# A change to a kernel

A Trainium2 kernel in raw Bass. Each change is traced through the code before it is run; then its result is given, and at the end why.

## The inputs

From the reference program:

~~~python
kernel_name = 'mk_decoder_preln_d2_seqx_r8_96b17c'
~~~

The reference program's inputs, by name, type and shape:

~~~text
x: float32 [4, 512, 128]
ctx_1024: float32 [4, 32, 128]
mask_1xSxS2_ff0: float32 [1, 512, 32]
mask_BxS2_bf0: bool [4, 32]
L0_attn_W_in: float32 [128, 4096]
L0_attn_b_in: float32 [4096]
L0_attn_W_out: float32 [1024, 128]
L0_attn_b_out: float32 [128]
L0_xattn_kernel_q: float32 [1, 1, 128, 128]
L0_xattn_kernel_k: float32 [1, 1, 128, 128]
L0_xattn_kernel_v: float32 [1, 1, 128, 128]
L0_xattn_bias_q: float32 [128]
L0_xattn_bias_k: float32 [128]
L0_xattn_bias_v: float32 [128]
L0_ffn_q_w: float32 [128, 128]
L0_ffn_q_b: float32 [128]
L0_ffn_k_w: float32 [128, 64]
L0_ffn_k_b: float32 [64]
L0_ffn_v_w: float32 [128, 64]
L0_ffn_v_b: float32 [64]
L0_ffn_o_w: float32 [128, 128]
L0_ffn_o_b: float32 [128]
L0_ffn_router_w: float32 [128, 8]
L0_ffn_router_b: float32 [8]
L0_ffn_w1: float32 [8, 128, 256]
L0_ffn_b1: float32 [8, 256]
L0_ffn_w2: float32 [8, 256, 128]
L0_ffn_b2: float32 [8, 128]
L1_attn_wq: float32 [128, 1024]
L1_attn_wk: float32 [128, 1024]
L1_attn_wv: float32 [128, 1024]
L1_attn_wo: float32 [1024, 128]
L1_attn_q_norm_w: float32 [1024]
L1_attn_k_norm_w: float32 [1024]
L1_xattn_Wq: float32 [128, 128]
L1_xattn_bq: float32 [128]
L1_xattn_Wkv: float32 [128, 256]
L1_xattn_bkv: float32 [256]
L1_xattn_Wout: float32 [128, 128]
L1_xattn_bout: float32 [128]
L1_ffn_w_gate: float32 [352, 128]
L1_ffn_w_up: float32 [352, 128]
L1_ffn_w_down: float32 [128, 352]
~~~

## The kernel

This version passes the check below. Parts that the changes do not touch are left out, as marked.

~~~python
from contextlib import ExitStack
import numpy as np
import concourse.bass as bass
from concourse import mybir
P = 128
B = 4
S = 512
QT = S // P
CK = 32
BANK = 512
BANKS = 8
H0, E0 = 16, 64
PAIRS = H0 // 2
UNITS = B * PAIRS
EPS0 = 1e-4
HC, KPH, HDC = 16, 4, 8
GROUPS = HC // 4
NE, FE = 8, 256
HD1 = 8
WINDOW = 16
NEG = -1e9
TILES1 = [(0, 128, 0, 0), (128, 112, 112, 1), (240, 112, 224, 1), (352, 112, 336, 1), (464, 48, 384, 2)]
HX, DX = 16, 8
FI = 352
FCH = [(0, 128), (128, 128), (256, 96)]
BLK = 16
ALU = mybir.AluOpType
ACT = mybir.ActivationFunctionType
AX = mybir.AxisListType
# ... lines 30 to 33 left out
def constant_columns():
# ... lines 35 to 37 left out
    half = part // E0
    cols["pairsum"] = (half[:, None] == half[None, :]).astype(np.float32)
    cols["ones"] = np.ones((P, P))
    row, head = part % 32, part // 32
# ... lines 42 to 44 left out
    for name, which in (("q", q_part), ("k", k_part)):
        cols[f"{name}_less_high"] = -(which >= 1).astype(np.float32)[:, None]
        cols[f"{name}_less_mid"] = -(which == 2).astype(np.float32)[:, None]
    cols["head_rows"] = (head[:, None] == np.arange(4)[None, :]).astype(np.float32)
    cols["eps_w"] = np.full((P, 1), EPS0)
    cols["eps_ln"] = np.full((P, 1), 1e-5)
    cols["eps_rms"] = np.full((P, 1), 1e-6)
    cols["xhead"] = (part[:, None] // DX == np.arange(HX)[None, :]).astype(np.float32)
    vmask = np.zeros((P, 4, P))
    for g in range(4):
        vmask[:, g, :] = (part[None, :] // DX == (4 * g + head)[:, None])
    cols["vhead"] = vmask.reshape(P, -1)
    cols["turn"] = np.tile(np.arange(NE, 0, -1)[None, :], (P, 1))
    return cols
def window_bias():
    slopes = (2.0 ** (-8.0 / HD1)) ** np.arange(HD1)
    out = np.zeros((3, P, HD1, P), np.float32)
    for kind, off in enumerate((0, 16, 80)):
        rel = np.arange(P)[None, :] - off - np.arange(P)[:, None]
        for h in range(HD1):
            out[kind, :, h, :] = np.where((rel > 0) | (rel < -WINDOW), NEG, slopes[h] * rel)
    return out.transpose(1, 0, 2, 3).reshape(P, -1)
def constant_places():
    at, places = 0, {}
    for name, a in constant_columns().items():
        places[name] = (at, a.shape[1])
        at += a.shape[1]
    return places, at
def psum_jobs():
    jobs = [(("tb", i), 1, [("bias_cols", i + 1)]) for i in range(2)]
    jobs += [(("ln", 0, b), 1, [("xt_ready", b + 1)]) for b in range(B)]
    def project(u):
        return [(("K", u), 1, [("k_sb", 2 * u + 2)]),
                (("QA", u), 1, [("mq_scaled", 2 * u + 1), ("mq_squared", 2 * u + 1)]),
                (("QB", u), 1, [("mq_scaled", 2 * u + 2), ("mq_squared", 2 * u + 2)]),
                (("V", u), 1, [("v_sb", u + 1)]),
                (("G", u), 1, [("g_sb", u + 1)])]
    def key_norms(u):
        return [(("k2", u), 1, [("k2_sb", u + 1)])]
    def weighted_values(u):
        return [(("PV", u), 1, [("h_done", u + 1)]), (("RS", u), 1, [("rs_log", u + 1)])]
    jobs += project(0) + key_norms(0)
    for u in range(UNITS):
        jobs += [(("S", u, c), 1, [("guarded", 8 * u + c + 1)]) for c in range(8)]
        if u >= 1:
            jobs += weighted_values(u - 1)
        if u + 1 < UNITS:
            jobs += project(u + 1) + key_norms(u + 1)
        if u >= 2 and (u - 2) % PAIRS == PAIRS - 1:
            jobs += [(("out0", (u - 2) // PAIRS), 1, [("x_new", (u - 2) // PAIRS + 1)])]
    jobs += weighted_values(UNITS - 1) + [(("out0", B - 1), 1, [("x_new", B)])]
    jobs += [(("xmask", 0), 1, [("mask_sb", 1)]), (("ctxT", 0), 1, [("ctxT_sb", 1)]),
             (("xk", 0), 1, [("xk_sb", 1)]), (("xv", 0), 1, [("xv_sum", 1)])]
# ... lines 98 to 105 left out
    jobs += stage_f_jobs()
    return jobs
def stage_c_jobs():
    jobs = [(("tb", 2), 1, [("expand_cols", 1)])]
    def prepare(w):
        value = [(("cV", w // GROUPS), 1, [("c_v", w // GROUPS + 1)])] if w % GROUPS == 0 else []
        return value + [(("cQ", w), 1, [("c_high", 2 * w + 1)]), (("cK", w), 1, [("c_high", 2 * w + 2)])]
    def maxima(w, i):
        return [(("cS", w, i), 2, [("c_max", 8 * w + i + 1)])]
    def turned_max(w):
        return [(("cM", w), 1, [("c_qm", w + 1)])]
    def back(w):
        b, g = divmod(w, GROUPS)
        return [(("cA", w), 1, [("c_ao", w + 1)])] + (
            [(("cT", b), 1, [("c_aot", b + 1)]), (("cO", b), 1, [("c_mla", b + 1)])] if g == GROUPS - 1 else [])
# ... lines 121 to 155 left out
    def start(n):
        b, ti = divmod(n, len(TILES1))
        out = []
        if ti == 0:
            for h in range(HD1):
                out += [(("dQ", b, h), 1, [("d_q", HD1 * b + h + 1)]), (("dK", b, h), 1, [("d_k", HD1 * b + h + 1)])]
            if b + 1 < B:
                out += [(("yt", b + 1, m), 1, [("xqk", 2 * (b + 1) + m + 1)]) for m in range(2)]
        return out + [(("dS", n), 2, [("d_biased", n + 1)]), (("dV", n), 2, [("d_v", n + 1)])]
    def finish(n):
        out = [(("dY", n), 2, [("d_y", n + 1)])]
        b, ti = divmod(n, len(TILES1))
        return out + ([(("out1", b), 1, [("x_new", 3 * B + b + 1)])] if ti == len(TILES1) - 1 else [])
# ... lines 169 to 195 left out
    def start(n):
        return [(("fG", n), 1, [("f_silu", n + 1)]), (("fU", n), 1, [("f_h", n + 1)])]
# ... lines 198 to 205 left out
def place_jobs(jobs):
    pos = 0
    fulls, user, placed = [0] * BANKS, [[]] * BANKS, {}
    for key, size, read in jobs:
# ... lines 210 to 218 left out
        pos += size
    return placed
def decoder_kernel(nc, a, out, stop=6):
    places, n_consts = constant_places()
    placed = place_jobs(psum_jobs())
    with ExitStack() as ctx:
        def sb(name, shape, dt=F32):
            return ctx.enter_context(nc.sbuf_tensor(name, shape, dt))
        sems = {}
        def sem(name):
            if name not in sems:
                sems[name] = ctx.enter_context(nc.semaphore(name))
            return sems[name]
        PS = ctx.enter_context(nc.psum_tensor("PS", [P, BANKS, BANK], F32))
        full_sem = [ctx.enter_context(nc.semaphore(f"bank_full{k}")) for k in range(BANKS)]
        def bank(key):
            k, size = placed[key][:2]
            return PS[:, k, :] if size == 1 else PS[:, k:k + size, :]
        def full(eng, key):
            k, _, value, _ = placed[key]
            eng.wait_ge(full_sem[k], value)
        C = sb("consts_sb", [P, n_consts])
        def const(name):
            at, n = places[name]
            return C[:, at:at + n]
        ident = const("ident")
        identb = sb("identb", [P, P], BF16)
        X = sb("X", [P, B, QT, P])
        Y = sb("Y", [P, B, QT, P])
        XT = sb("XT", [P, B, S])
        STAT = sb("STAT", [P, B, QT, 6])
        MV = sb("MV", [P, B, QT, 2])
        RSTD = sb("RSTD", [P, B, 2, QT])
        BROW = sb("BROW", [64, P])
        NROW = sb("NROW", [64, P])
        BT0 = sb("BT0", [P, 64])
        BN = sb("BN", [P, 64])
        NCOL = {}
        n = 0
        for name, rows in (("L0_xattn_bias_q", 1), ("L0_xattn_bias_k", 1), ("L0_ffn_o_b", 1),
                           ("L0_ffn_b1", 16), ("L1_attn_q_norm_w", 8), ("L1_attn_k_norm_w", 8),
                           ("L1_xattn_bq", 1), ("L1_xattn_bkv", 2)):
            NCOL[name] = n
            n += rows
        WQ = sb("WQ", [P, H0, 2, E0])
        WKVG = sb("WKVG", [P, 3, H0, E0])
        Wout = sb("Wout", [P, PAIRS, P])
        BV = sb("BV", [P, H0, E0])
        Bout = sb("Bout", [P, P])
        XK = sb("XK", [P, 3, P])
        BXV = sb("BXV", [P, P])
        CTX = sb("CTX", [P, P])
        CTXT = sb("CTXT", [P, P])
        QW = sb("QW", [P, P])
        KW = sb("KW", [P, HC * KPH])
        VW = sb("VW", [P, HC * KPH])
        BVC = sb("BVC", [P, HC * KPH])
        OW = sb("OW", [P, P])
        RW = sb("RW", [P, NE])
        RB = sb("RB", [P, NE])
# ... lines 279 to 281 left out
        QKROW = sb("QKROW", [1, 2 * GROUPS, P])
        BQK = sb("BQK", [P, 2 * GROUPS])
        ARENA = sb("ARENA", [P, 27900])
        def carve(at, shape, dt=F32):
            n = int(np.prod(shape))
            words = n if dt == F32 else n // 2
            t = ARENA[:, at:at + words]
            if dt != F32:
                t = t.bitcast(dt)
            if len(shape) > 1:
                names = "abcd"[:len(shape)]
                t = t.rearrange(f"p ({' '.join(names)}) -> p {' '.join(names)}",
                                **{c: s for c, s in zip(names, shape)})
            return t, at + words
# ... lines 296 to 298 left out
        SK, at = carve(at, [2, S])
        KSQ, at = carve(at, [S])
        VA, at = carve(at, [3, QT, P])
        GA, at = carve(at, [3, S])
# ... lines 303 to 308 left out
        MSK = sb("MSK", [P, QT, P])
# ... lines 310 to 331 left out
        PT_SLOTS = 12
# ... lines 333 to 337 left out
        RT = []
# ... lines 339 to 350 left out
        GM = flat_kvg[:, 2048:2304].rearrange("p (m d) -> p m d", m=2)
# ... lines 352 to 366 left out
        WT = [SM.rearrange("p a h q -> p (a h q)")[:, i * 1024:(i + 1) * 1024].rearrange("p (c d) -> p c d", c=8) for i in range(2)]
        ZY = YM
        flat_w1 = W1[:].rearrange("p e f -> p (e f)")
        flat_w2 = W2[:].rearrange("p e c d -> p (e c d)")
        EW, FW = {}, {}
# ... lines 372 to 380 left out
        MB = sb("MB", [P, B, CK])
        SIGN = sb("SIGN", [P, 1], U32)
# ... lines 383 to 432 left out
            def prepare(w):
                b, g = divmod(w, GROUPS)
                if g == 0:
                    pe.wait_ge(sem("xt_ready"), 2 * B + b + 1)
                    o = begin(("cV", b))
                    for kt in range(QT):
                        mm = pe.matmul(o[:, kt * 64:kt * 64 + 64], XT[:, b, kt * P:(kt + 1) * P], VW[:],
                                       start=True, stop=True)
                    done(mm, ("cV", b))
                for side, key in enumerate(("cQ", "cK")):
                    o = begin((key, w))
                    done(pe.matmul(o, WX[:, side, g, :], XT[:, b], start=True, stop=True), (key, w))
            def maxima(w, i):
                t, jp = divmod(i, 2)
                if i == 0:
                    pe.wait_ge(sem("c_qs"), w + 1)
                    pe.wait_ge(sem("c_km"), w + 1)
                o = begin(("cS", w, i))
                for j in range(2):
                    mm = pe.matmul(o[:, j, :], QS[:, w % 2, t * P:(t + 1) * P], KM[:, w % 2, 2 * jp + j, :],
                                   start=True, stop=True)
                done(mm, ("cS", w, i))
            def turned_max(w):
                pe.wait_ge(sem("c_tmx"), w + 1)
                o = begin(("cM", w)).bitcast(BF16)
                for t in range(QT):
                    mm = pe.transpose(o[:, t * P:(t + 1) * P], TMX[:, w % 2, t, :], identb[:])
                done(mm, ("cM", w))
            def shifted(w, i):
                kp, j = divmod(i, 4)
                if i == 0:
                    pe.wait_ge(sem("c_qm"), w + 1)
                o = begin(("cP", w, i))
                for k in range(2):
                    kt = 2 * kp + k
                    mm = pe.matmul(o[:, k, :], KM[:, w % 2, j, kt * P:(kt + 1) * P], QS[:, w % 2, :],
                                   start=True, stop=True)
                done(mm, ("cP", w, i))
            def values(w):
                b, g = divmod(w, GROUPS)
                pe.wait_ge(sem("c_v"), b + 1)
                o = begin(("cV4", w))
                for kt in range(QT):
                    for j in range(4):
                        n = 8 * w + 4 * (kt // 2) + j
                        pe.wait_ge(sem("c_exp"), n + 1)
                        mm = pe.matmul(o[32 * j:32 * j + 32, :], VC[:, b % 2, kt, 4 * g + j, :],
                                       PT[:, n % PT_SLOTS, kt % 2, :], start=kt == 0, stop=kt == QT - 1)
                done(mm, ("cV4", w))
# ... lines 482 to 531 left out
            def up(i):
                b, e = divmod(i, NE)
                for c in range(2):
                    o = begin(("h1", i, c))
                    done(pe.matmul(o, W1[:, e, c * P:(c + 1) * P], XT[:, b], start=True, stop=True), ("h1", i, c))
# ... lines 537 to 554 left out
        def scalar_c(act):
            last = B * GROUPS - 1
            def prepare(w):
                g = w % GROUPS
                for side, key in enumerate(("cQ", "cK")):
                    full(act, (key, w))
                    if w:
                        act.wait_ge(sem("c_qs" if side == 0 else "c_km"), w)
                    c = side * GROUPS + g
                    act.activation(V32[:, side], bank((key, w)), ACT.Identity,
                                   bias=BQK[:, c:c + 1]).then_inc(sem("c_v32"), 1)
                    act.activation(HI[:, side], bank((key, w)), ACT.Identity,
                                   bias=BQK[:, c:c + 1]).then_inc(sem("c_high"), 1)
            def out_copy(w):
                full(act, ("cV4", w))
                if w >= 2:
                    full(act, ("cA", w - 2))
                act.copy(AOS[:, w % 2], bank(("cV4", w))).then_inc(sem("c_aos"), 1)
            def back(w):
                b, g = divmod(w, GROUPS)
                if g == GROUPS - 1:
                    full(act, ("cT", b))
                    act.copy(AOT[0:64, :], bank(("cT", b))[0:64, :]).then_inc(sem("c_aot"), 1)
                    full(act, ("cO", b))
                    c = NCOL["L0_ffn_o_b"]
                    act.activation(XT[:, b], bank(("cO", b)), ACT.Identity, bias=BN[:, c:c + 1]).then_inc(sem("c_mla"), 1)
            act.wait_ge(sem("expand_cols"), 1)
            prepare(0)
# ... lines 583 to 608 left out
        def vector_c(dve, link):
# ... lines 610 to 624 left out
            def prepare(w):
                b, g = divmod(w, GROUPS)
                if g == 0:
                    full(dve, ("cV", b))
                    for kt in range(QT):
                        ins = dve.tensor_tensor(VC[:, b % 2, kt, :, 0:KPH],
                                                bank(("cV", b))[:, kt * 64:kt * 64 + 64].rearrange("p (h c) -> p h c", c=KPH),
                                                BVC.rearrange("p (h c) -> p h c", c=KPH), ALU.add)
                    ins.then_inc(sem("c_v"), 1)
                for side, name in enumerate("qk"):
                    dve.wait_ge(sem("c_high"), 2 * w + side + 1)
# ... lines 636 to 641 left out
                    if side == 0:
                        ins.then_inc(sem("c_qs"), 1)
                    else:
                        link(ins)
                for j in range(4):
                    ins = dve.tensor_scalar(KM[:, w % 2, j], KST, const("head_rows")[:, j:j + 1], None, ALU.mult)
                ins.then_inc(sem("c_km"), 1)
            def maxima(w):
                for i in range(8):
                    t, jp = divmod(i, 2)
                    full(dve, ("cS", w, i))
                    dve.tensor_reduce(NMX[:, w % 2, t, 2 * jp:2 * jp + 2], bank(("cS", w, i)), AX.X, ALU.max,
                                      negate=True).then_inc(sem("c_max"), 1)
            def split_maxima(w):
                dve.wait_ge(sem("c_max"), 8 * w + 8)
                part = [TMX[:, w % 2].rearrange("p t (j r) -> p t j r", r=32)[:, :, :, 24 + k] for k in range(3)]
                link(dve.tensor_copy(part[0], NMX[:, w % 2]))
                link(dve.tensor_tensor(RMX, NMX[:, w % 2], part[0], ALU.subtract))
                link(dve.tensor_copy(part[1], RMX))
                dve.tensor_tensor(part[2], RMX, part[1], ALU.subtract).then_inc(sem("c_tmx"), 1)
            def add_maxima(w):
                full(dve, ("cM", w))
                dve.wait_ge(sem("c_qs"), w + 1)
                dve.tensor_tensor(QS[:, w % 2], QS[:, w % 2], bank(("cM", w)).bitcast(BF16)[:, 0:S],
                                  ALU.add).then_inc(sem("c_qm"), 1)
            def back(w):
                b, g = divmod(w, GROUPS)
                full(dve, ("cA", w))
                if w:
                    dve.wait_ge(sem("c_ao"), w)
                o = bank(("cA", w)).rearrange("p (t j r) -> p t j r", t=QT, j=4)
                link(dve.reciprocal(RCP, o[:, :, :, KPH]))
                for t in range(QT):
                    ins = dve.tensor_tensor(
                        AOTOK[:, b % 2, t, g * 16:g * 16 + 16].rearrange("p (j c) -> p j c", c=KPH), o[:, t, :, 0:KPH],
                        RCP[:, t, :].unsqueeze(2).to_broadcast([P, 4, KPH]), ALU.mult)
                ins.then_inc(sem("c_ao"), 1)
            prepare(0)
            maxima(0)
# ... lines 681 to 707 left out
            def largest(p, one_hot):
                link(dve.tensor_reduce(RS1[3], p, AX.X, ALU.max))
                link(dve.tensor_tensor(EQ, p, bc(RS1[3]), ALU.is_equal))
                link(dve.tensor_tensor(RT[10], EQ, turn, ALU.mult))
                link(dve.tensor_reduce(RS1[4], RT[10], AX.X, ALU.max))
                link(dve.tensor_tensor(one_hot, RT[10], bc(RS1[4]), ALU.is_equal))
# ... lines 714 to 742 left out
        def pool_c(pool):
            for b in range(B):
                pool.wait_ge(sem("ln_y"), 2 * B + b + 1)
                pool.tensor_tensor(X[:, b], X[:, b], Y[:, b], ALU.add).then_inc(sem("xy"), 1)
            for i in range(B * NE):
                b = i // NE
                pool.wait_ge(sem("weighed"), i + 1)
                pool.wait_ge(sem("acc_set"), b + 1)
                if i:
                    pool.wait_ge(sem("summed"), i)
                pool.tensor_tensor(ACC[:, b % 2], ACC[:, b % 2], TMP[:, i % 2], ALU.add).then_inc(sem("summed"), 1)
# ... lines 754 to 782 left out
            def turn_y(b):
                for m in range(2):
                    pe.wait_ge(sem("ym"), 2 * b + m + 1)
                    o = begin(("yt", b, m))
                    for t in range(QT):
                        mm = pe.transpose(o[:, t * P:(t + 1) * P], YM[:, m, t, :], ident)
                    done(mm, ("yt", b, m))
# ... lines 790 to 865 left out
            def turn_y(b):
                for m in range(2):
                    full(act, ("yt", b, m))
                    act.copy(XQK[:, b % 2, m], bank(("yt", b, m))).then_inc(sem("xqk"), 1)
            def start(n):
                b, ti = divmod(n, len(TILES1))
                if ti == 0:
                    for h in range(HD1):
                        full(act, ("dK", b, h))
                        c = NCOL["L1_attn_k_norm_w"] + h
                        act.activation(KT1[:, h], bank(("dK", b, h)), ACT.Copy, scale=BN[:, c:c + 1]).then_inc(sem("d_k"), 1)
                    if b + 1 < B:
                        turn_y(b + 1)
            def softmax(n):
                nq = TILES1[n % len(TILES1)][1]
                act.wait_ge(sem("d_max"), n + 1)
                for h in range(HD1):
                    act.activation(SM[0:nq, n % 3, h], SM[0:nq, n % 3, h], ACT.Exp, bias=NM1[0:nq, n % 3, h:h + 1],
                                   accum_out=SUM1[0:nq, n % 3, h:h + 1]).then_inc(sem("d_exp"), 1)
            def turned(n):
                nq = TILES1[n % len(TILES1)][1]
                full(act, ("dT", n))
                act.copy(PT1[:, n % 2, :, 0:nq], bank(("dT", n)).rearrange("p k (h c) -> p (k h) c", c=P)[:, :, 0:nq]
                         ).then_inc(sem("d_pt"), 1)
# ... lines 890 to 902 left out
        def vector_d(dve, link, layernorm, add_to_stream):
# ... lines 904 to 913 left out
            def scale_y(b):
                dve.wait_ge(sem("r_rms"), b + 1)
                for m in range(2):
                    if b:
                        full(dve, ("yt", b - 1, m))
                    else:
                        dve.wait_ge(sem("ss"), B)
                    dve.tensor_tensor(YM[:, m], Y[:, b], RMS[:, b, m].unsqueeze(2).to_broadcast([P, QT, P]),
                                      ALU.mult).then_inc(sem("ym"), 1)
            def start(n):
                b, ti = divmod(n, len(TILES1))
                if ti == 0:
                    if b + 1 < B:
                        scale_y(b + 1)
                    for h in range(HD1):
                        full(dve, ("dQ", b, h))
                        c = NCOL["L1_attn_q_norm_w"] + h
                        dve.tensor_scalar(QT1[:, h], bank(("dQ", b, h)), BN[:, c:c + 1], None, ALU.mult).then_inc(sem("d_q"), 1)
                nq, kind = TILES1[ti][1], TILES1[ti][3]
                full(dve, ("dS", n))
# ... lines 934 to 947 left out
            def finish(n):
                b, ti = divmod(n, len(TILES1))
                q0, nq = TILES1[ti][0:2]
                full(dve, ("dY", n))
                dve.tensor_copy(YT1[:, :, q0:q0 + nq], bank(("dY", n)).rearrange("p k (h c) -> p (k h) c", c=P)[:, :, 0:nq]
                                ).then_inc(sem("d_y"), 1)
                if ti == len(TILES1) - 1:
                    add_to_stream(3, b, ("out1", b))
            def weights(n):
                nq = TILES1[n % len(TILES1)][1]
                dve.wait_ge(sem("d_exp"), HD1 * (n + 1))
                link(dve.reciprocal(RC1[0:nq, n % 3], SUM1[0:nq, n % 3]))
                dve.tensor_tensor(SM[0:nq, n % 3], SM[0:nq, n % 3],
                                  RC1[0:nq, n % 3].unsqueeze(2).to_broadcast([nq, HD1, P]), ALU.mult).then_inc(sem("d_norm"), 1)
# ... lines 962 to 971 left out
        STEPS = B * QT
        SCALEX = float(DX ** -0.5)
# ... lines 974 to 987 left out
            def scores(n):
                b, t = divmod(n, QT)
                pe.wait_ge(sem("e_q"), b + 1)
                pe.wait_ge(sem("e_kx"), b + 1)
                o = begin(("eS", n))
                done(pe.matmul(o, QTX[:, b, t * P:(t + 1) * P], KX[:, b].rearrange("p h j -> p (h j)"), start=True, stop=True),
                     ("eS", n))
# ... lines 995 to 1018 left out
        def scalar_e(act, rstd, xt_out):
# ... lines 1020 to 1022 left out
            act.activation(KTX.rearrange("p b j -> p (b j)"), bank(("eK", 0))[:, 0:P], ACT.Identity,
                           bias=BN[:, c:c + 1]).then_inc(sem("e_k"), 1)
            for b in range(B):
                rstd(4, b)
# ... lines 1027 to 1029 left out
            for b in range(B):
                full(act, ("eQ", b))
                act.activation(QTX[:, b], bank(("eQ", b)), ACT.Identity, bias=BN[:, c:c + 1]).then_inc(sem("e_q"), 1)
            def turned(n):
                b, t = divmod(n, QT)
                full(act, ("eT", n))
                act.copy(PTE[:, b % 2, :, t * P:(t + 1) * P], bank(("eT", n)).rearrange("p (g q) -> p g q", g=4)
                         ).then_inc(sem("e_pt"), 1)
                if t == QT - 1:
                    full(act, ("eO", b))
                    act.copy(OTE[:, b % 2], bank(("eO", b))).then_inc(sem("e_o"), 1)
# ... lines 1041 to 1069 left out
            def sums(n):
                dve.wait_ge(sem("e_exp"), n + 1)
                if n >= 2:
                    dve.wait_ge(sem("e_p"), n - 1)
                link(dve.tensor_reduce(SUE[:, n % 2], PE1[:, n % 3], AX.X, ALU.add))
                dve.reciprocal(RCE[:, n % 2], SUE[:, n % 2]).then_inc(sem("e_rc"), 1)
# ... lines 1076 to 1098 left out
        def pool_e(pool):
            pool.wait_ge(sem("e_weights_in"), 16 * 13)
            for b in range(B):
                pool.wait_ge(sem("ln_y"), 4 * B + b + 1)
                pool.tensor_tensor(X[:, b], X[:, b], EW["bias_out"].unsqueeze(1).to_broadcast([P, QT, P]),
                                   ALU.add).then_inc(sem("xb4"), 1)
            for n in range(STEPS):
                pool.wait_ge(sem("e_rc"), n + 1)
                pool.tensor_tensor(PE1[:, n % 3], PE1[:, n % 3], RCE[:, n % 2].unsqueeze(2).to_broadcast([P, HX, CK]),
                                   ALU.mult).then_inc(sem("e_p"), 1)
        def quantize(dve, link, rows, src, n, dst, name):
# ... lines 1110 to 1120 left out
            A, U, W = QA_[r, 0:n], QB_[r, 0:n], QC_[r, 0:n]
            M = QD_[r, 0:n]
# ... lines 1123 to 1152 left out
            def start(n):
                b, t = divmod(n, QT)
                pe.wait_ge(sem("f_x"), b + 1)
                for i, key in enumerate(("fG", "fU")):
                    o = begin((key, n))
                    done(pe.matmul(o[:, 0:FI], XQT[:, b, t * P:(t + 1) * P], WGU[:, i, :], start=True, stop=True), (key, n))
            def down(n):
                pe.wait_ge(sem("f_ht"), n + 1)
                o = begin(("fD", n))
                for c, (r0, k) in enumerate(FCH):
                    mm = pe.matmul(o[:, 0:P], HQT[0:k, n % 2, c, :], WD[0:k, c, :], start=c == 0, stop=c == 2)
                done(mm, ("fD", n))
# ... lines 1165 to 1189 left out
            def silu(n):
                full(act, ("fG", n))
                if n >= 3:
                    act.wait_ge(sem("f_h"), n - 2)
                act.activation(SG[:, n % 3], bank(("fG", n))[:, 0:FI], ACT.Silu).then_inc(sem("f_silu"), 1)
            def turned(n):
                full(act, ("fT", n))
                if n >= 2:
                    full(act, ("fD", n - 2))
                act.copy(HQT[:, n % 2, 0:2, :].rearrange("p c d -> p (c d)"), bank(("fT", n))[:, 0:2 * P])
                act.copy(HQT[0:96, n % 2, 2, :], bank(("fT", n))[0:96, 2 * P:3 * P]).then_inc(sem("f_ht"), 1)
# ... lines 1201 to 1231 left out
            def add(n):
                b, t = divmod(n, QT)
                full(dve, ("fD", n))
                dve.tensor_tensor(X[:, b, t], X[:, b, t], bank(("fD", n))[:, 0:P], ALU.add).then_inc(sem("x_final"), 1)
# ... lines 1236 to 1249 left out
        def _(sp):
# ... lines 1251 to 1256 left out
            for kind in range(3):
                sp.dma_start(WKVG[:, kind], w_in[:, kind + 1]).then_inc(sem("win_in"), 16)
            b_in = a["L0_attn_b_in"].rearrange("(r e) -> r e", e=E0)
            for half in range(2):
# ... lines 1261 to 1289 left out
            if stop > 3:
                sp.wait_ge(sem("g_sb"), UNITS)
                for t, src in ((WQK1[0], a["L1_attn_wq"]), (WQK1[1], a["L1_attn_wk"]), (WV1, a["L1_attn_wv"]),
                               (WO1, a["L1_attn_wo"].rearrange("(h p) d -> p h d", p=P))):
# ... lines 1294 to 1320 left out
        LOADS_XW = 16 * 9
        @block.tensor
        def _(pe):
            order = iter(placed)
            def begin(key):
                assert next(order) == key, key
                for name, value in placed[key][3].items():
                    pe.wait_ge(sem(name), value)
                return bank(key)
            def done(mm, key):
                mm.then_inc(full_sem[placed[key][0]], 1)
            def transposes(key, src):
                o = begin(key)
                for t in range(QT):
                    mm = pe.transpose(o[:, t * P:(t + 1) * P], src[:, t, :], ident)
                done(mm, key)
            def ln_turn(k, b):
                pe.wait_ge(sem("ln_y"), k * B + b + 1)
                transposes(("ln", k, b), Y[:, b])
            def wpair(p, kind):
                return WKVG[:, kind, 2 * p:2 * p + 2, :].rearrange("p h e -> p (h e)")
            def project(u):
                b, p = divmod(u, PAIRS)
                o = begin(("K", u))
                done(pe.matmul(o, wpair(p, 0), XT[:, b], start=True, stop=True), ("K", u))
                for hd, key in ((0, "QA"), (1, "QB")):
                    o = begin((key, u))
                    w = WQ[:, 2 * p + hd].rearrange("p a e -> p (a e)")
                    done(pe.matmul(o, w, XT[:, b], start=True, stop=True), (key, u))
                o = begin(("V", u))
                for kt in range(QT):
                    mm = pe.matmul(o[:, kt * P:(kt + 1) * P], XT[:, b, kt * P:(kt + 1) * P], wpair(p, 1),
                                   start=True, stop=True)
                done(mm, ("V", u))
                o = begin(("G", u))
                done(pe.matmul(o, wpair(p, 2), XT[:, b], start=True, stop=True), ("G", u))
            def key_norms(u):
                o = begin(("k2", u))
                pe.wait_ge(sem("ksq"), 2 * u + 2)
                for kt in range(QT):
                    mm = pe.matmul(o[:, kt * P:(kt + 1) * P], KSQ[:, kt * P:(kt + 1) * P], const("pairsum"),
                                   start=True, stop=True)
                done(mm, ("k2", u))
            def scores(u):
                pe.wait_ge(sem("mq_scaled"), 2 * u + 2)
                pe.wait_ge(sem("mq_squared"), 2 * u + 2)
                pe.wait_ge(sem("k_sb"), 2 * u + 2)
                for c in range(8):
                    hd, kt = divmod(c, QT)
                    o = begin(("S", u, c))
                    done(pe.matmul(o, SK[:, hd, kt * P:(kt + 1) * P], MQ[:, hd, :], start=True, stop=True),
                         ("S", u, c))
            def weighted_values(u):
                pe.wait_ge(sem("w_ready"), 2 * u + 2)
# ... lines 1375 to 1387 left out
            def project_out(b):
                pe.wait_ge(sem("h_done"), (b + 1) * PAIRS)
                o = begin(("out0", b))
                for t in range(QT):
                    for p in range(PAIRS):
                        mm = pe.matmul(o[:, t * P:(t + 1) * P], HT[:, b % 2, p, t * P:(t + 1) * P], Wout[:, p, :],
                                       start=p == 0, stop=p == PAIRS - 1)
                done(mm, ("out0", b))
            pe.wait_ge(sem("consts_in"), 16)
# ... lines 1397 to 1442 left out
            for b in range(B):
                pe.wait_ge(sem("logits"), b + 1)
                o = begin(("xo", b))
                r = slice(b * CK, (b + 1) * CK)
                for t in range(QT):
                    mm = pe.matmul(o[:, t * P:(t + 1) * P], LT[r, b, t * P:(t + 1) * P], xv[r, :],
# ... lines 1449 to 1457 left out
                tensor_e(pe, begin, done, ln_turn)
            if stop > 5:
                tensor_f(pe, begin, done)
        @block.scalar
        def _(act):
            def rstd(k, b, eps="eps_ln"):
                act.wait_ge(sem("ln_stats"), k * B + b + 1)
                act.activation(RSTD[:, b, 0], MV[:, b, :, 1], ACT.Ln, bias=const(eps)).then_inc(sem("ln_log"), 1)
                act.wait_ge(sem("ln_log"), k * B + b + 1)
                act.activation(RSTD[:, b, 1], RSTD[:, b, 0], ACT.Exp, scale=-0.5).then_inc(sem("ln_rstd"), 1)
            def xt_out(k, b):
                full(act, ("ln", k, b))
                act.copy(XT[:, b], bank(("ln", k, b))).then_inc(sem("xt_ready"), 1)
            def squares(u):
                p = u % PAIRS
                for hd, key in ((0, "QA"), (1, "QB")):
                    full(act, (key, u))
                    r = slice(64, 128) if hd == 0 else slice(0, 64)
                    c = 4 * (2 * p + hd)
                    act.activation(MQ[r, hd, :], bank((key, u))[r, :], ACT.Square,
                                   bias=BT0[r, c:c + 1]).then_inc(sem("mq_squared"), 1)
            def root(u, hd):
                act.wait_ge(sem("guarded"), 8 * u + 4 * hd + 4)
                d = D[:, u % 2, hd].rearrange("p k q -> p (k q)")
                act.activation(d, d, ACT.Sqrt).then_inc(sem("rooted"), 1)
            def weights(u):
                act.preload_act_table_set("natural_log_exp_and_others")
                for hd in range(2):
                    d = D[:, u % 2, hd].rearrange("p k q -> p (k q)")
                    act.wait_ge(sem("rooted"), 2 * u + hd + 1)
                    act.activation(d, d, ACT.Ln, bias=const("eps_w")).then_inc(sem("logged"), 1)
                if u >= 1:
                    row_sums(u - 1)
                for hd in range(2):
                    d = D[:, u % 2, hd].rearrange("p k q -> p (k q)")
                    act.wait_ge(sem("logged"), 2 * u + hd + 1)
                    act.activation(d, d, ACT.Exp, scale=-2.0).then_inc(sem("w_ready"), 1)
                    if hd == 0 and u + 1 < UNITS:
                        squares(u + 1)
            def row_sums(u):
                full(act, ("RS", u))
                if u >= 1:
                    act.wait_ge(sem("rs_inv"), u)
                act.activation(LR, bank(("RS", u)), ACT.Ln, bias=const("eps_w")).then_inc(sem("rs_log"), 1)
                act.wait_ge(sem("rs_log"), u + 1)
                if u >= 1:
                    act.wait_ge(sem("gr"), u)
                act.activation(RR, LR, ACT.Exp, scale=-1.0).then_inc(sem("rs_inv"), 1)
            act.wait_ge(sem("consts_in"), 16)
# ... lines 1507 to 1509 left out
            for b in range(B):
                xt_out(0, b)
            act.wait_ge(sem("bias_cols"), 2)
            squares(0)
            for u in range(UNITS):
# ... lines 1515 to 1518 left out
            full(act, ("xmask", 0))
            act.wait_ge(sem("h_done"), UNITS)
            act.copy(MT, bank(("xmask", 0))).then_inc(sem("mask_sb"), 1)
            full(act, ("ctxT", 0))
            act.copy(CTXT[:], bank(("ctxT", 0))[:, 0:P]).then_inc(sem("ctxT_sb"), 1)
            full(act, ("xk", 0))
            c = NCOL["L0_xattn_bias_k"]
            act.activation(xkT, bank(("xk", 0))[:, 0:P], ACT.Relu, bias=BN[:, c:c + 1]).then_inc(sem("xk_sb"), 1)
            for b in range(B):
                rstd(1, b)
# ... lines 1529 to 1531 left out
            for b in range(B):
                full(act, ("xq", b))
                act.activation(xqT[:, b], bank(("xq", b)), ACT.Relu, bias=BN[:, c:c + 1]).then_inc(sem("xq_sb"), 1)
            for b in range(B):
                full(act, ("xs", b))
# ... lines 1537 to 1552 left out
        def _(dve):
            steps = [0]
            def link(ins):
                steps[0] += 1
                ins.then_inc(sem("dve_chain"), 1)
                dve.wait_ge(sem("dve_chain"), steps[0])
            def stats(k, b):
                if k:
                    dve.wait_ge(sem("x_new"), (k - 1) * B + b + 1)
                else:
                    dve.wait_ge(sem("x_in"), 16 * B)
                for t in range(QT):
                    ins = dve.bn_stats(STAT[:, b, t, :], X[:, b, t, :])
                link(ins)
                for t in range(QT):
                    ins = dve.bn_aggr(MV[:, b, t, :], STAT[:, b, t, :])
                ins.then_inc(sem("ln_stats"), 1)
            def normalize(k, b):
                dve.wait_ge(sem("ln_rstd"), k * B + b + 1)
                dve.wait_ge(sem("ln_stats"), k * B + b + 1)
                for t in range(QT):
                    ins = dve.tensor_scalar(Y[:, b, t, :], X[:, b, t, :], MV[:, b, t, 0:1],
                                            RSTD[:, b, 1, t:t + 1], ALU.subtract, ALU.mult)
                ins.then_inc(sem("ln_y"), 1)
            def layernorm(k):
                for b in range(B):
                    stats(k, b)
                    if b:
                        normalize(k, b - 1)
                normalize(k, B - 1)
            def evacuate(u):
                p = u % PAIRS
                full(dve, ("K", u))
                for hd in range(2):
                    r = slice(hd * 64, hd * 64 + 64)
                    c = 4 * (2 * p + hd) + 1
                    dve.tensor_scalar(SK[r, hd, :], bank(("K", u))[r, :], BT0[r, c:c + 1], None,
                                      ALU.add).then_inc(sem("k_sb"), 1)
                for hd, key in ((0, "QA"), (1, "QB")):
                    full(dve, (key, u))
                    r = slice(hd * 64, hd * 64 + 64)
                    c = 4 * (2 * p + hd)
                    dve.tensor_scalar(MQ[r, hd, :], bank((key, u))[r, :], BT0[r, c:c + 1], -2.0,
                                      ALU.add, ALU.mult).then_inc(sem("mq_scaled"), 1)
                full(dve, ("V", u))
                dve.tensor_tensor(VA[:, u % 3], bank(("V", u)).rearrange("p (k e) -> p k e", k=QT),
                                  BV[:, 2 * p:2 * p + 2, :].rearrange("p h e -> p (h e)").unsqueeze(1)
                                  .to_broadcast([P, QT, P]), ALU.add).then_inc(sem("v_sb"), 1)
                full(dve, ("G", u))
                if u >= 3:
                    dve.wait_ge(sem("gr"), u - 2)
                for hd in range(2):
                    r = slice(hd * 64, hd * 64 + 64)
                    c = 4 * (2 * p + hd) + 3
                    ins = dve.tensor_scalar(GA[r, u % 3, :], bank(("G", u))[r, :], BT0[r, c:c + 1], None, ALU.add)
                ins.then_inc(sem("g_sb"), 1)
            def key_norms(u):
                full(dve, ("k2", u))
                dve.tensor_copy(K2[:, u % 2], bank(("k2", u)).rearrange("p (k h e) -> p k h e", k=QT, h=2)[:, :, :, 0]
                                ).then_inc(sem("k2_sb"), 1)
            def guard(u, c):
                hd, kt = divmod(c, QT)
                if c == 0:
                    dve.wait_ge(sem("k2_sb"), u + 1)
                full(dve, ("S", u, c))
                dve.tensor_scalar(D[:, u % 2, hd, kt, :], bank(("S", u, c)), K2[:, u % 2, kt, hd:hd + 1], 1e-30,
                                  ALU.add, ALU.max).then_inc(sem("guarded"), 1)
            def gated(u):
                full(dve, ("PV", u))
                dve.wait_ge(sem("gr"), u + 1)
                b, p = divmod(u, PAIRS)
                dve.tensor_tensor(HT[:, b % 2, p, :], bank(("PV", u)), GR, ALU.mult).then_inc(sem("h_done"), 1)
            def add_to_stream(k, b, key):
                full(dve, key)
                dve.tensor_tensor(X[:, b], X[:, b], bank(key).rearrange("p (t d) -> p t d", t=QT),
                                  ALU.add).then_inc(sem("x_new"), 1)
            dve.wait_ge(sem("consts_in"), 16)
            dve.tensor_copy(identb[:], ident).then_inc(sem("identb_ready"), 1)
            full(dve, ("tb", 0))
            dve.tensor_copy(BT0[:], bank(("tb", 0))[:, 0:64]).then_inc(sem("bias_cols"), 1)
            full(dve, ("tb", 1))
            dve.tensor_copy(BN[:, 0:38], bank(("tb", 1))[:, 0:38]).then_inc(sem("bias_cols"), 1)
            dve.memset(SK[64:128, 0, :], 1.0)
            dve.memset(SK[0:64, 1, :], 1.0)
            layernorm(0)
            dve.wait_ge(sem("bias_cols"), 2)
            dve.wait_ge(sem("bcast_in"), 48)
            evacuate(0)
            key_norms(0)
            for u in range(UNITS):
                for c in range(4):
                    if c == 0 and u >= 2:
                        full(dve, ("RS", u - 2))
                    guard(u, c)
                for c in range(4, 8):
                    guard(u, c)
                if u + 1 < UNITS:
                    evacuate(u + 1)
                if u >= 1:
                    gated(u - 1)
                if u + 1 < UNITS:
                    key_norms(u + 1)
                if u >= 2 and (u - 2) % PAIRS == PAIRS - 1:
                    b = (u - 2) // PAIRS
                    if b == 0:
                        dve.wait_ge(sem("x_biased"), B)
                    add_to_stream(0, b, ("out0", b))
            gated(UNITS - 1)
            add_to_stream(0, B - 1, ("out0", B - 1))
            layernorm(1)
            full(dve, ("xv", 0))
            dve.tensor_tensor(xtmp, bank(("xv", 0))[:, 0:P], BXV[:], ALU.add).then_inc(sem("xv_sum"), 1)
            dve.wait_ge(sem("xv_sum"), 1)
            dve.tensor_scalar(xv, xtmp, 0.0, None, ALU.max).then_inc(sem("xv_sb"), 1)
            dve.wait_ge(sem("mask_sb"), 1)
            for b in range(B):
                r = slice(b * CK, (b + 1) * CK)
                dve.wait_ge(sem("xs_relu"), b + 1)
                dve.tensor_tensor(LT[r, b], LT[r, b], MT[r, :], ALU.add).then_inc(sem("logits"), 1)
# ... lines 1672 to 1676 left out
            if stop > 2:
                layernorm(2)
                vector_c(dve, link)
            if stop > 3:
                vector_d(dve, link, layernorm, add_to_stream)
            if stop > 4:
                vector_e(dve, link, layernorm, add_to_stream)
            if stop > 5:
                vector_f(dve, link, stats, normalize)
        @block.gpsimd
        def _(pool):
            pool.memset(QKROW[:], 0.0).then_inc(sem("row_set"), 1)
            pool.wait_ge(sem("row_set"), 1)
            pool.memset(QKROW[:, GROUPS:].rearrange("o g (j r) -> o (g j) r", r=32)[:, :, 24:27], 1.0
                        ).then_inc(sem("row_set"), 1)
            def key_squares(u):
                for hd in range(2):
                    r = slice(hd * 64, hd * 64 + 64)
                    pool.wait_ge(sem("k_sb"), 2 * u + hd + 1)
                    pool.tensor_tensor(KSQ[r, :], SK[r, hd, :], SK[r, hd, :], ALU.mult).then_inc(sem("ksq"), 1)
                    pool.wait_ge(sem("ksq"), 2 * u + hd + 1)
            def sum_weights(u):
                for hd in range(2):
                    n = 2 * u + hd
                    pool.wait_ge(sem("w_ready"), n + 1)
                    if n:
                        pool.wait_ge(sem("w_summed"), n)
                    pool.tensor_tensor(WPAIR, D[:, u % 2, hd, 0:2], D[:, u % 2, hd, 2:4], ALU.add
                                       ).then_inc(sem("w_paired"), 1)
                    pool.wait_ge(sem("w_paired"), n + 1)
                    if u >= 2:
                        full(pool, ("RS", u - 2))
                    pool.tensor_tensor(WSUM[:, u % 2, hd], WPAIR[:, 0], WPAIR[:, 1], ALU.add).then_inc(sem("w_summed"), 1)
            def scale_gates(u):
                pool.wait_ge(sem("rs_inv"), u + 1)
                pool.wait_ge(sem("g_sb"), u + 1)
                if u >= 1:
                    pool.wait_ge(sem("h_done"), u)
                pool.tensor_tensor(GR, GA[:, u % 3, :], RR, ALU.mult).then_inc(sem("gr"), 1)
                pool.wait_ge(sem("gr"), u + 1)
            key_squares(0)
            pool.wait_ge(sem("bcast_in"), 48)
            for b in range(B):
                pool.wait_ge(sem("ln_y"), b + 1)
                pool.tensor_tensor(X[:, b], X[:, b], Bout[:].unsqueeze(1).to_broadcast([P, QT, P]),
                                   ALU.add).then_inc(sem("x_biased"), 1)
            pool.wait_ge(sem("x_biased"), B)
            for u in range(UNITS):
                if u >= 1:
                    scale_gates(u - 1)
                if u + 1 < UNITS:
                    key_squares(u + 1)
                sum_weights(u)
            scale_gates(UNITS - 1)
            if stop > 2:
                pool_c(pool)
            if stop > 4:
                pool_e(pool)
def kernel(**inputs):
    import numpy as _np
    import concourse.bacc as _bacc
    from concourse import mybir as _mybir
    from concourse.bass_utils import run_bass_kernel_spmd as _run
    nc = _bacc.Bacc("TRN2", target_bir_lowering=False, num_devices=1)
    given = dict(inputs)
    given["consts"] = _np.concatenate([c.astype(_np.float32) for c in constant_columns().values()], axis=1)
    given["window_bias"] = window_bias()
    arrays, aps = {}, {}
    for name, value in given.items():
        v = _np.ascontiguousarray(value)
        arrays[f"in_{name}_dram"] = v
        aps[name] = nc.dram_tensor(f"in_{name}_dram", v.shape, _mybir.dt.from_np(v.dtype), kind="ExternalInput").ap()
    result = nc.dram_tensor("out_0_dram", (B, S, P), _mybir.dt.float32, kind="ExternalOutput").ap()
    decoder_kernel(nc, aps, result)
    r = _run(nc, [arrays], core_ids=[0])
    return r.results[0]["out_0_dram"]
~~~

## The check

Each version is built for the chip and then run in the instruction-level simulator with its race detector on. The run must end, and the outputs must be finite and agree with the reference within bounds. A version can fail by a data race, a semaphore race, a deadlock, NaN or inf, wrong values, a read of memory that it has not written, or a refusal by the build. The simulator fills memory that was never written with NaN and refuses most reads of bytes that still belong to an earlier tile.

## Change 1, to the kernel above

~~~diff
--- before.py
+++ after.py
@@ -74,7 +74,7 @@
     jobs = [(("tb", i), 1, [("bias_cols", i + 1)]) for i in range(2)]
     jobs += [(("ln", 0, b), 1, [("xt_ready", b + 1)]) for b in range(B)]
     def project(u):
-        return [(("K", u), 1, [("k_sb", 2 * u + 2)]),
+        return [(("K", u), 1, [("k_sb", 2 * u + 2), ("ksq", u + 1)]),
                 (("QA", u), 1, [("mq_scaled", 2 * u + 1), ("mq_squared", 2 * u + 1)]),
                 (("QB", u), 1, [("mq_scaled", 2 * u + 2), ("mq_squared", 2 * u + 2)]),
                 (("V", u), 1, [("v_sb", u + 1)]),
@@ -252,6 +252,7 @@
         BROW = sb("BROW", [64, P])
         NROW = sb("NROW", [64, P])
         BT0 = sb("BT0", [P, 64])
+        BPAIR = sb("BPAIR", [P, 2, PAIRS])
         BN = sb("BN", [P, 64])
         NCOL = {}
         n = 0
@@ -1356,7 +1357,7 @@
                 done(pe.matmul(o, wpair(p, 2), XT[:, b], start=True, stop=True), ("G", u))
             def key_norms(u):
                 o = begin(("k2", u))
-                pe.wait_ge(sem("ksq"), 2 * u + 2)
+                pe.wait_ge(sem("ksq"), u + 1)
                 for kt in range(QT):
                     mm = pe.matmul(o[:, kt * P:(kt + 1) * P], KSQ[:, kt * P:(kt + 1) * P], const("pairsum"),
                                    start=True, stop=True)
@@ -1470,6 +1471,10 @@
                 act.copy(XT[:, b], bank(("ln", k, b))).then_inc(sem("xt_ready"), 1)
             def squares(u):
                 p = u % PAIRS
+                full(act, ("K", u))
+                if u:
+                    full(act, ("k2", u - 1))
+                act.activation(KSQ, bank(("K", u)), ACT.Square, bias=BPAIR[:, 0, p:p + 1]).then_inc(sem("ksq"), 1)
                 for hd, key in ((0, "QA"), (1, "QB")):
                     full(act, (key, u))
                     r = slice(64, 128) if hd == 0 else slice(0, 64)
@@ -1601,11 +1606,8 @@
                 full(dve, ("G", u))
                 if u >= 3:
                     dve.wait_ge(sem("gr"), u - 2)
-                for hd in range(2):
-                    r = slice(hd * 64, hd * 64 + 64)
-                    c = 4 * (2 * p + hd) + 3
-                    ins = dve.tensor_scalar(GA[r, u % 3, :], bank(("G", u))[r, :], BT0[r, c:c + 1], None, ALU.add)
-                ins.then_inc(sem("g_sb"), 1)
+                dve.tensor_scalar(GA[:, u % 3, :], bank(("G", u)), BPAIR[:, 1, p:p + 1], None, ALU.add
+                                  ).then_inc(sem("g_sb"), 1)
             def key_norms(u):
                 full(dve, ("k2", u))
                 dve.tensor_copy(K2[:, u % 2], bank(("k2", u)).rearrange("p (k h e) -> p k h e", k=QT, h=2)[:, :, :, 0]
@@ -1630,6 +1632,12 @@
             dve.tensor_copy(identb[:], ident).then_inc(sem("identb_ready"), 1)
             full(dve, ("tb", 0))
             dve.tensor_copy(BT0[:], bank(("tb", 0))[:, 0:64]).then_inc(sem("bias_cols"), 1)
+            dve.wait_ge(sem("bias_cols"), 1)
+            kinds = BT0[:].rearrange("p (q h k) -> p h k q", h=2, k=4)
+            for hd in range(2):
+                r = slice(hd * 64, hd * 64 + 64)
+                for i, kind in enumerate((1, 3)):
+                    dve.tensor_copy(BPAIR[r, i, :], kinds[r, hd, kind, :])
             full(dve, ("tb", 1))
             dve.tensor_copy(BN[:, 0:38], bank(("tb", 1))[:, 0:38]).then_inc(sem("bias_cols"), 1)
             dve.memset(SK[64:128, 0, :], 1.0)
@@ -1689,12 +1697,6 @@
             pool.wait_ge(sem("row_set"), 1)
             pool.memset(QKROW[:, GROUPS:].rearrange("o g (j r) -> o (g j) r", r=32)[:, :, 24:27], 1.0
                         ).then_inc(sem("row_set"), 1)
-            def key_squares(u):
-                for hd in range(2):
-                    r = slice(hd * 64, hd * 64 + 64)
-                    pool.wait_ge(sem("k_sb"), 2 * u + hd + 1)
-                    pool.tensor_tensor(KSQ[r, :], SK[r, hd, :], SK[r, hd, :], ALU.mult).then_inc(sem("ksq"), 1)
-                    pool.wait_ge(sem("ksq"), 2 * u + hd + 1)
             def sum_weights(u):
                 for hd in range(2):
                     n = 2 * u + hd
@@ -1713,8 +1715,6 @@
                 if u >= 1:
                     pool.wait_ge(sem("h_done"), u)
                 pool.tensor_tensor(GR, GA[:, u % 3, :], RR, ALU.mult).then_inc(sem("gr"), 1)
-                pool.wait_ge(sem("gr"), u + 1)
-            key_squares(0)
             pool.wait_ge(sem("bcast_in"), 48)
             for b in range(B):
                 pool.wait_ge(sem("ln_y"), b + 1)
@@ -1724,8 +1724,6 @@
             for u in range(UNITS):
                 if u >= 1:
                     scale_gates(u - 1)
-                if u + 1 < UNITS:
-                    key_squares(u + 1)
                 sum_weights(u)
             scale_gates(UNITS - 1)
             if stop > 2:
~~~

### Trace

1. Hunks in order.
- `psum_jobs`: the `K` job gains the release condition `("ksq", u + 1)`.
- New SBUF tensor `BPAIR`, `[P, 2, PAIRS]` fp32.
- PE `key_norms`: the `ksq` count goes from `2 * u + 2` to `u + 1`.
- ACT `squares`: new `Square` from bank `("K", u)` into `KSQ` on all 128 partitions, bias from `BPAIR`, one `ksq` increment, behind `full` on `K` and on `("k2", u - 1)`.
- DVE `evacuate`: two half-partition adds into `GA` become one, scalar from `BPAIR[:, 1, p:p + 1]`.
- DVE start: `bias_cols >= 1`, then four copies `BT0` to `BPAIR`, with no increment.
- Pool: `key_squares` and its calls removed, and `pool.wait_ge(sem("gr"), u + 1)` removed.

2. Space and operands. `BPAIR` takes 2 × 8 × 4 = 64 bytes a partition; no sum is needed. The activation reads PSUM, writes SBUF, and takes a `[128, 1]` fp32 SBUF bias. The `GA` add has one PSUM input and one SBUF pointer scalar. Both are legal forms.

3. Do the indices of `BPAIR` match the old columns? `"p (q h k) -> p h k q"` with h=2, k=4 gives q = 64/8 = 8 and column 8q + 4h + k. The old column was `4 * (2 * p + hd) + kind` = 8p + 4hd + kind, with kind 1 for the key bias and 3 for the gate bias. For p=0, hd=0: columns 1 and 3. For p=7, hd=1: 61 and 63. `KSQ[r]` was `SK[r, hd]` squared, that is (K + bias)², which `Square` with that bias computes. Values agree.

4. Who writes `BPAIR` before its readers? The copies read `BT0` behind `dve.wait_ge(sem("bias_cols"), 1)`; only the `BT0` copy can have given that count, since the second increment is issued later. ACT reads `BPAIR` after `act.wait_ge(sem("bias_cols"), 2)`. Count 2 comes from the `BN` copy, which follows the four copies on DVE. The Trainium skill, "PSUM — Partial Sum Buffer", states that the VectorE queue is strict FIFO and that an increment attached to an engine instruction fires at its completion; it does not say outright that this covers earlier writes. The DVE reader in `evacuate(0)` sits behind `dve.wait_ge(sem("bias_cols"), 2)` and all of `layernorm(0)`. This looks closed, with a small residue from the copies having no increment of their own.

5. Do the `ksq` counts hold? ACT calls `squares(0)` once and `squares(u + 1)` inside `weights(u)` for u + 1 < 32, so 32 increments in unit order. PE `key_norms(0)` needs 1, `key_norms(15)` needs 16, `key_norms(31)` needs 32. One engine increments, so each count has one meaning. Reuse of the `K` bank needs `k_sb` at 2u + 2 and `ksq` at u + 1, which covers both readers. `place_jobs` is partly left out; the `QA` jobs already carry two conditions.

6. Overwrite of `KSQ`. `squares(u)` writes it while PE `key_norms(u - 1)` was the last reader. `full(act, ("k2", u - 1))` follows the increment that `done` attaches to the last of those four matmuls, and matmuls complete in program order. The write is ordered.

7. Can the new release condition close a cycle? Banks are taken in sequence: `tb` jobs 0–1, `ln` 2–5, then `K`0 at position 6, `QA` 7, `QB` 8, `V` 9, `G` 10, `k2` 11, `S`(0, 0..7) 12–19. With 8 banks, and if banks rotate by position, bank 6 is next used at position 14, after `key_norms(0)` has already needed `ksq` 1. In a middle unit the order is `PV`, `RS`, `K`, `QA`, `QB`, `V`, `G`, `k2`, so eight jobs after `K` is again past `k2`. ACT's `squares(u + 1)` needs `K`(u + 1), which PE issues after `weighted_values(u - 1)`; it needed `QA`(u + 1), a later job, already. No cycle appears.

8. Removed Pool waits. `key_squares` took with it `k_sb >= 2u + hd + 1` and `ksq >= 2u + hd + 1`. Pool read `SK` there, and no Pool read of `SK` remains. `GR` was guarded by `gr >= u + 1` on Pool. The next write, `scale_gates(u + 1)`, sits behind `h_done >= u + 1`; that increment comes from `gated(u)`, which itself follows `dve.wait_ge(sem("gr"), u + 1)`. So write u of `GR` and its read both precede write u + 1. The neighbour `sum_weights` touches `D`, `WPAIR`, `WSUM`, none of which `scale_gates` writes. `GA` reuse keeps `gr >= u - 2` on DVE, and `RR` keeps `gr >= u` on ACT.

9. Two engines now read bank `("K", u)`. What keeps them apart? DVE: `full(dve, ("K", u))`, then reads of `bank(("K", u))[r, :]` for partitions 0–63 and 64–127. ACT: `full(act, ("K", u))`, then a read of partitions 0–127, all 512 columns. Both are released by the same `bank_full` count.
- u=0: ACT passes `bias_cols >= 2` early and stands at `full(act, ("K", 0))`. DVE passes `bias_cols`, `bcast_in`, and stands at `full(dve, ("K", 0))`. The one matmul increment frees both. ACT has no `k_sb` wait, and DVE has no `ksq` wait.
- u=16: ACT arrives after the first `Exp` of `weights(15)`, which follows `guarded` counts up to 128 through `rooted` and `logged`. DVE starts `evacuate(16)` after `guard(15, 7)`. `guarded` is incremented before the `K` reads, so it does not order them against ACT.
- u=31: the same chain; `full(act, ("k2", 30))` concerns the previous unit only.
ACT lines 1507–1509 and 1515–1518 are left out.

10. Do the shared `QA` and `QB` banks show that such sharing is harmless? For `QA`, DVE reads partitions 0–63 and ACT reads `slice(64, 128)`; for `QB` the halves swap. These are different quadrants. The new `K` read overlaps DVE in all four quadrants. The same skill page states that any two engines on one bank and 32-partition quadrant at once raise `PSUM_COLLISION`, a ScalarE read against a VectorE read included, while different quadrants run clean. This pair is an unordered bank conflict, starting at unit 0.

11. Weighing. The build, indices and counts hold, and no deadlock shows. The missing order between ACT's `Square` and DVE's two `tensor_scalar` reads of bank `("K", 0)` exists on every schedule, and at u=0 both engines start on the same increment. The `BPAIR` residue of step 4 comes earlier but is only possible, and is of the same class. The remaining doubt is whether the race detector reports a read against a read in PSUM. The forecast is a data race in the form of a PSUM bank conflict.

Verdict before the run: it fails with a data race (chance of passing: 30 in 100).

### Result

The version failed with a data race.

~~~text
PsumBankConflict: PSUM bank conflict (core 0): Activation READ(PS) and the earlier DVE READ(PS) both use PSUM bank 6, partitions 0-31, and nothing orders them: the earlier instruction is DVE instruction #58 and engine Activation is only synchronized with DVE instructions through #57.
Prior Instruction I-8450 : DVE TensorScalarPtr wait:S[bank_full6]>=1 out=[dt.float32@ARENA_set+17408:[[27900, 64], [1, 512]]] in=[dt.float32@PS_set+3072:[[4096, 64], [1, 512]], dt.float32@BT0_set+1:[[64, 64], [1, 1]]] op0=AluOpType.add reverse0=False op1=AluOpType.bypass reverse1=False apply_transpose=False is_tensor_scalar_addr=False is_scalar_tensor_tensor=False is_tensor_tensor_scan=False negate_second_output=False  update:S[k_sb]++1
Current Instruction I-6159 : ACT Activation wait:S[bank_full6]>=1 out=[dt.float32@ARENA_set+18432:[[27900, 128], [1, 512]]] in=[dt.float32@PS_set+3072:[[4096, 128], [1, 512]], dt.float32@BPAIR_set:[[16, 128], [1, 1]], 1, 0] func=ActivationFunctionType.Square  update:S[ksq]++1
~~~

## Trying a fix

Step 9 found this fault: bank 6 holds `("K", 0)`. DVE #58 is the first `k_sb` add of `evacuate(0)`, and the `Square` into `KSQ` waits only for `bank_full6`. A repair must order ACT after both DVE reads, thus `k_sb` at `2 * u + 2`; `QA` and `QB` split by quadrant.

~~~diff
--- before.py
+++ after.py
@@ -1473,4 +1473,5 @@
                 p = u % PAIRS
                 full(act, ("K", u))
+                act.wait_ge(sem("k_sb"), 2 * u + 2)
                 if u:
                     full(act, ("k2", u - 1))
~~~

Count `2 * u + 2` includes both DVE reads of the `K` bank, so the `Square` follows them. DVE reaches `evacuate(u + 1)` after `guard(u, 7)`, which ACT already needs through `rooted`, so no cycle appears. The next `k_sb` increment needs scores that wait for this unit's `mq_squared`, so the count is safe. Left-out arena reuse of `KSQ` could hide a second fault, but a pass is likely. Chance of passing: 86 in 100.

The patched version passed the check.

The pass confirms that `k_sb` at `2 * u + 2` puts the `Square` behind both DVE reads, without a deadlock; the patched version was not run on a chip. The patch cures the fault and keeps the whole change. The try's "must" is too strong: DVE's two reads placed behind `ksq` at `u + 1` would also keep the readers apart; that order was not run. The wait's place also orders more than the conflict needs: ACT's later `QA` and `QB` squares also wait for the two DVE reads of `K`. Moving the wait and the `Square` below those squares is another place, not run.

## Why change 1 failed

The deciding rule comes from the Trainium skill, "PSUM — Partial Sum Buffer": two engines on one bank and 32-partition quadrant at once raise `PSUM_COLLISION`, and colliding readers mostly get wrong data. On a chip the two reads would collide whenever they overlap in time. Before the change DVE was the bank's only reader, and Pool squared `SK` from SBUF behind `k_sb`.

The trace in hindsight. Steps 9 and 10 decided it. The result settles step 11's doubt: the detector reports read against read in PSUM. It confirms bank 6 for `K` of unit 0, which step 7 assumed with `place_jobs` left out. Step 9 could not see ACT's lines 1507–1509, before `squares(0)`; the message shows that they give no order with #58. The patched version ran through the later units, so the check found no fault in the `ksq` counts of step 5, the removed Pool waits of step 8 or the `BPAIR` copies of step 4.

To carry over. When a change makes one of TensorE, ScalarE and VectorE use a PSUM bank that another of them also uses, compare the 32-partition quadrants of the two accesses, reads and writes alike. Where they overlap, look for a chain of one or more semaphore waits that puts one access after the other; a common wait on the producing matmul does not order two readers.
